# A change to a kernel

A Trainium2 kernel in raw Bass. Each change is traced through the code before it is run; then its result is given, and at the end why.

## The kernel

This version passes the check below. Parts that the changes do not touch are left out, as marked.

~~~python
from contextlib import ExitStack
import concourse.bass as bass
from concourse import mybir
ALU = mybir.AluOpType
ACT = mybir.ActivationFunctionType
F32 = mybir.dt.float32
AX_X = mybir.AxisListType.X
NT = 32
NP = 16
SMALL = 2.0 ** -40
NBK = 8
NEG = -1000000000.0
MAGIC = 12582912.0
RW = 128
HALF = 14
PARTS = ((0, HALF), (HALF, NT))
SLOTS = [2 * (b - a) + 7 for a, b in PARTS]
NS = sum(SLOTS)
GROUPS = [(c, min(4, end - c)) for start, end in ((0, SLOTS[0]), (SLOTS[0], NS)) for c in range(start, end, 4)]
# ... lines 20 to 25 stand in the diff
RANGE = 3 * PARTN
HALF3 = 16
RW3 = 257
PARTS3 = ((0, HALF3), (HALF3, NT))
# ... lines 30 to 33 left out
NG3 = len(GROUPS3)
NO3 = 8
GROUP3_OF = {c + j: g for g, (c, n) in enumerate(GROUPS3) for j in range(n)}
SQ = ["L0q", "L0k", "L0v", "L0o", "L2q", "L2k", "L2v", "L2o", "q0", "q0r", "q1", "q1r", "k0", "k0r", "k1", "k1r",
      "va", "vt", "o3", "ffn3"]
# ... lines 39 to 45 stand in the diff
    def __init__(self, sem, by, counts):
        self.sem, self.by, self.up = sem, by, (sem, by)
        self.first, total = {}, 0
# ... lines 49 to 51 left out
    def at(self, stage, i):
        return self.by * (self.first[stage] + i + 1)
class Eng:
    def __init__(self, e, own):
        self.e, self.own, self.n, self.met, self.prev = e, own, 0, {}, None
    def wait_ge(self, sig, stage, i):
        if i >= 0 and self.met.get(sig.sem.name, 0) < sig.at(stage, i):
            self.met[sig.sem.name] = sig.at(stage, i)
            self.e.wait_ge(sig.sem, sig.at(stage, i))
    def after(self, n):
        if self.met.get(self.own.name, 0) < n:
            self.met[self.own.name] = n
            self.e.wait_ge(self.own, n)
    def tick(self, ins):
        ins.then_inc(self.own, 1)
        self.n += 1
        return self.n
# ... lines 69 to 72 left out
    def raises(self, ins, sig, stage, i):
        ins.then_inc(*sig.up)
        self.prev = (sig.sem, sig.at(stage, i))
    def step(self, f, *a, **k):
        self.after(self.n)
        return self.tick(f(*a, **k))
def build(nc, x, ctx_in, mask, wsq, rows, consts, wq2, w1a, w2a, w1b, w2b, b1, b2, upw, dnw, out):
    with ExitStack() as es:
        def sb(name, shape, dt=F32):
            return es.enter_context(nc.sbuf_tensor(name, shape, dt))
        def psum(name, n):
            return es.enter_context(nc.psum_tensor(name, [128, n], F32))
        def sig(name, by=1, **counts):
            return Sig(es.enter_context(nc.semaphore(name)), by, counts)
        V, S, G, T = nc.vector, nc.scalar, nc.gpsimd, nc.tensor
        rows3 = sb("rows3", [128, NT, RW3])
        XA, X = rows3[:, :, 0:128], rows3[:, :, 128:256]
# ... lines 90 to 96 left out
        K = {"ident": k_ident[:, :]}
        for names, tile_ in ((SMALLS, k_small), (WIDES, k_wide)):
            at = 0
# ... lines 100 to 102 left out
        at = sum(CST[n] for n in SMALLS)
        C = k_small[:, at:at + len(COL)]
        M = k_small[:, at + len(COL):at + len(COL) + 8 * len(SM)].rearrange("p (n e) -> p n e", e=8)
        zero = sb("zero", [128, 8 * RW + 1])
# ... lines 107 to 116 left out
        uni = sb("uni", [128, 12288])
        Qx = sb("Qx", [128, 2048])
# ... lines 119 to 125 left out
        gb2 = sb("gb2", [128, 1024])
# ... lines 127 to 155 left out
        su = [uni[:, 8192 + 128 * i:8320 + 128 * i] for i in range(9)]
# ... lines 157 to 161 left out
        rt = sb("rt", [128, 3400])
        rts = sb("rts", [128, 64])
        trash = sb("trash", [128, 64])
        gaps, gaps1 = sb("gaps", [128, NT]), sb("gaps1", [128, NT])
        etF = [sb(f"etF{i}", [128, 48], mybir.dt.int32) for i in range(2)]
# ... lines 167 to 175 stand in the diff
        idxT = sb("idxT", [128, NG3, 4], mybir.dt.uint32)
        idxS = sb("idxS", [128, NT, 2], mybir.dt.uint32)
        idxG = sb("idxG", [128, NT, 2], mybir.dt.uint32)
# ... lines 179 to 181 left out
        b0, b1p, b2p = psum("b0", 512), psum("b1", 512), psum("b2", 512)
# ... lines 183 to 187 left out
        ident, ones, tri = K["ident"], K["ones"], K["tri"]
# ... lines 189 to 207 left out
        ld_ctx = [sig(f"ld_ctx{q}", 16, su=1) for q in range(4)]
        ld_wa, ld_rows, ld_rest = sig("ld_wa", 16, su=1), sig("ld_rows", 16, su=1), sig("ld_rest", 16, su=2)
# ... lines 210 to 223 stand in the diff
        s_eo, s_exp, s_zero = sig("s_eo", su=1), sig("s_exp", su=1), sig("s_zero", su=2)
        s_tr, s_cc, s_bv, s_bo = sig("s_tr", su=8), sig("s_cc", su=8), sig("s_bv", su=1), sig("s_bo", su=1)
# ... lines 226 to 234 left out
        b_Kx, b_Vc, b_xr = (sig(n, A0=NP, A1=NP, A2=NP) for n in ("b_Kx", "b_Vc", "b_xr"))
# ... lines 236 to 242 left out
        c_xb, c_ks, c_qs, c_Vt, c_Vc, c_y, c_ve2, c_rs2, c_N, c_Nc, c_Z, c_xz = (
            sig(n, A3=NP) for n in ("c_xb", "c_ks", "c_qs", "c_Vt", "c_Vc", "c_y", "c_ve2", "c_rs2", "c_N", "c_Nc", "c_Z", "c_xz"))
        c_K, c_rk, c_Q, c_rq, c_Kx = (sig(n, A3=2 * NP) for n in ("c_K", "c_rk", "c_Q", "c_rq", "c_Kx"))
# ... lines 246 to 257 stand in the diff
        f_dn, f_yo = sig("f_dn", F0=NS, F1=16, F3=NS3), sig("f_yo", F0=NGF, F1=16, F3=NG3)
        q_nm, q_z, q_ab, q_out, q_Y, q_xr = (sig(n, F2=NBK) for n in ("q_nm", "q_z", "q_ab", "q_out", "q_Y", "q_xr"))
        n_fx, n_xs, n_nx = (sig(n, F3=NP) for n in ("n_fx", "n_xs", "n_nx"))
        n_tab, n_ht, n_hcA, n_hcV = sig("n_tab", F0=2, F3=2), sig("n_ht", F3=NS3), sig("n_hcA", F3=NS3 // 2), sig("n_hcV", F3=NS3 - NS3 // 2)
        own = {n: es.enter_context(nc.semaphore(n + "_own")) for n in ("sp", "pool", "act", "dve", "pe")}
        KINDS = {"A0": 0, "A1": 1, "A2": 2, "A3": 3}
        NEXT = {"A0": "F0", "A1": "F1", "A2": "F2", "A3": "F3"}
        def sp_setup(q):
            q.e.dma_start(ident[:, :], consts["ident"]).then_inc(*ld_id.up)
# ... lines 267 to 272 left out
            q.e.dma_start(k_wide[:, :], consts["wide"]).then_inc(*ld_rest.up)
            q.e.dma_start(W[:, 4:len(SQ), :], wsq[:, 4:len(SQ), :]).then_inc(*ld_rest.up)
            for i in range(1, 4):
                q.e.dma_start(cin[:, 8 * i:8 * i + 8, :], cv[:, 8 * i:8 * i + 8, :]).then_inc(*ld_ctx[i].up)
# ... lines 277 to 284 stand in the diff
            q.e.dma_start(SP["F1"][1][0:128, :], zero[:, 0:128]).then_inc(*zeroed.up)
            q.e.dma_start(SP["F3"][0].rearrange("(p r) d -> p r d", p=128),
                          zero[:, 8 * RW + 1 - RW3:8 * RW + 1].unsqueeze(1).to_broadcast([128, NS3, RW3])).then_inc(*zeroed.up)
        def sp_values(q, v):
            q.wait_ge(b_Vc, "A1", v - 4)
            for h in range(2):
                q.e.dma_start(values_of(v)[64 * h:64 * h + 64], cvk[:, 4 * v:4 * v + 4, :]).then_inc(*ld_v[v % 4].up)
        def sp_weights(q, L, wa, wb, dst2):
            for e in range(8):
                q.e.dma_start(W1[:, e, :], wa[e]).then_inc(*ld_w[e].up)
# ... lines 295 to 302 stand in the diff
            o = uni[:, 9216 + 512 * (i % 2):][:, 0:128 * n]
            q.wait_ge(f_yo, L, i)
# ... lines 305 to 314 stand in the diff
                q.wait_ge(f_et, L, i - 4)
                q.e.dma_start(ring1(i), SP[L][0][8192 + RANGE * i:8192 + RANGE * (i + 1), :].rearrange("(p c) d -> p c d", c=3)
                              ).then_inc(*fetched[i % 4].up)
            for i in range(16):
                to = SP[L][1][128 + RANGE * i:128 + RANGE * (i + 1), :]
                q.wait_ge(f_yo, L, i)
                q.e.dma_start(to.rearrange("(c p) d -> p c d", c=3) if i < 8 else to.rearrange("(p c) d -> p c d", c=3),
# ... lines 322 to 337 stand in the diff
                q.wait_ge(scat[h], L, PARTS3[h][1] - PARTS3[h][0] - 1)
                sp_fetch(q, L, g, *GROUPS3[g])
# ... lines 340 to 342 left out
            for i in range(NO3):
                q.wait_ge(sent[i], L, sum(n for _, n in GROUPS3[i::NO3]) - 1)
        def sp_program(e):
            q = Eng(e, own["sp"])
            sp_setup(q)
# ... lines 348 to 356 stand in the diff
            q.e.dma_start(B1[:, :, :], b1).then_inc(*ld_bias.up)
            q.e.dma_start(b2r[:, :, :], b2.unsqueeze(0).to_broadcast([128, 8, 128])).then_inc(*ld_bias.up)
            sp_rows(q, "F1")
            sp_sparse(q, "F1")
            q.e.dma_start(big2[:, 0:2048].rearrange("p (t k) -> p t k", t=NT), mv_).then_inc(*ld_mask.up)
            q.wait_ge(m_rs, "F2", NBK - 1)
# ... lines 363 to 369 stand in the diff
        def values_of(v):
# ... lines 371 to 379 stand in the diff
        def rows1(i):
            return uni[0:PARTN, 7168 + 512 * (i % 2):7552 + 512 * (i % 2)].rearrange("p (c d) -> p c d", c=3)
        def ring_of(L, i, n):
            wide = RW3 if L == "F3" else RW
            return uni[:, 4 * wide * (i % 4):][:, 0:wide * n].rearrange("p (c d) -> p c d", c=n)
# ... lines 385 to 400 left out
        def xT_of(g):
            return uni[:, 8192 + 512 * (g % 2):][:, 0:512]
        def part_of(c):
            return int(c >= SLOTS[0])
# ... lines 405 to 410 stand in the diff
        def places1(h):
            t0, t1 = PARTS1[h]
            at = 8192 if h == 0 else PARTN * (t0 - PARTS1[0][1])
            return uni[:, at:at + PARTN * (t1 - t0)].rearrange("p (t n) -> p t n", n=PARTN)
# ... lines 415 to 446 left out
        def pe_sums(p):
# ... lines 448 to 453 left out
            T.transpose(bS[:, 640:768], su[5], ident[:, :]).then_inc(*s_sums.up)
        def pe_ranks(p, L, h):
            o, n = ranks_at(h)
            both = rt[:, 640:640 + n]
            if h == 0:
                p.wait_ge(b_Vc, "A0", HALF // 2 + 5)
# ... lines 460 to 465 stand in the diff
            def turn(g):
                c, n = GROUPS[g]
                pe_turn(p, L, g, n)
            def up(c):
# ... lines 470 to 476 left out
                ins.then_inc(*f_up.up)
            def down(c):
# ... lines 479 to 481 left out
                p.wait_ge(f_yo, L, g - 2)
# ... lines 483 to 486 left out
            p.wait_ge(b_xr, "A0", NP - 1)
# ... lines 488 to 490 left out
            for i in range(NS + 2):
                if i < NS:
# ... lines 493 to 497 left out
                    if i == SLOTS[0]:
                        turn(GA)
                    if i == GROUPS[g][0] + 1 and g + 1 < NGF and g + 1 != GA:
                        turn(g + 1)
# ... lines 502 to 507 stand in the diff
            kind, F = KINDS[L], NEXT[L]
# ... lines 509 to 521 left out
            def QK(v):
# ... lines 523 to 528 left out
                T.matmul(b1p[:, 256:512], w_(f"L{kind}q"), pxT[v % 2], start=True, stop=True).then_inc(*b_QK.up)
            def VP(v):
                rhs = w_(f"L{kind}v")
                p.wait_ge(b_Vc, L, v - 1)
# ... lines 533 to 596 left out
            def XT(t):
# ... lines 598 to 600 left out
                T.transpose(b7[:, 288:416], XA[:, t, 0:128], ident[:, :]).then_inc(*t_xT.up)
            def LG(t):
                p.wait_ge(t_xc, F, t)
                T.matmul(b7[:, 416 + 8 * (t % 2):424 + 8 * (t % 2)], xT1[t % 2][:, :], sm(f"r{kind}"), start=True, stop=True).then_inc(*t_lg.up)
            for s in range(-2, NT + (9 if kind < 2 else 5)):
# ... lines 606 to 632 left out
                    AV(s - 2)
                if s % 2 == 0 and pair(s // 2 + 1):
# ... lines 635 to 640 stand in the diff
                    for g in LATER[s]:
                        pe_context(p, g)
        def pe_cross(p, L):
# ... lines 644 to 651 left out
            def KR(v, g):
# ... lines 653 to 657 left out
                T.matmul(b1p[:, 256:512], w_(f"k{g}r"), keys, start=True, stop=True).then_inc(*c_K.up)
            def QR(v, g):
# ... lines 660 to 663 left out
                T.matmul(b1p[:, 256:512], w_(f"q{g}r"), xxT[v % 2], start=True, stop=True).then_inc(*c_Q.up)
# ... lines 665 to 774 left out
        def pe_centre(p, L, t, seen):
# ... lines 776 to 778 left out
            T.transpose(b7[:, 288:416], XA[:, t, :], ident[:, :]).then_inc(*t_xT.up)
# ... lines 780 to 782 left out
        def pe_ranks3(p, L, h):
            o, n = ranks3_at(h)
            picks = rt[:, 640:640 + n]
            if h == 0:
                p.wait_ge(c_rq, "A3", 2 * NP - 1)
            p.wait_ge(f_oh, L, h)
            T.matmul(o[:, 0:n], ones[:, :], picks, start=True, stop=True)
# ... lines 790 to 796 stand in the diff
            ins.then_inc(*f_et.up)
        def pe_ranks1(p, L, h):
# ... lines 799 to 801 left out
            p.wait_ge(f_oh, L, 2 * h)
            T.matmul(counts, ones[:, :], picks, start=True, stop=True)
            T.matmul(before, tri[:, :], picks, start=True, stop=True).then_inc(*f_rk.up)
        def pe_table1(p, L, h):
            t0, t1 = PARTS1[h]
            p.wait_ge(f_oh, L, 2 * h + 1)
            for t in range(t0, t1):
                ins = T.matmul(table1(h), place1(t), expert1(t), start=t == t0, stop=t == t1 - 1)
            if h == len(PARTS1) - 1:
                ins.then_inc(*f_rk.up)
        def pe_sparse(p, L):
            def turn(i):
                if i < 8:
                    p.wait_ge(gathered[i], L, 2)
                else:
                    p.wait_ge(fetched[i % 4], L, (i - 8) // 4)
# ... lines 818 to 820 left out
                ins.then_inc(*f_et.up)
# ... lines 822 to 877 left out
        def pe_nearest(p, L):
            xT3 = [turned3(i) for i in range(2)]
            _, hm, hT = zip(*(hidden3(i) for i in range(3)))
# ... lines 881 to 959 left out
        def act_pairs(a, L, after):
            kind, F = KINDS[L], NEXT[L]
# ... lines 962 to 1249 left out
        def act_nearest(a, L):
            gs, _, hT = zip(*(hidden3(i) for i in range(3)))
# ... lines 1252 to 1333 left out
            d.tick(V.tensor_scalar(dec[:, :], K["dist"], col("td"), -1.0, ALU.mult, ALU.mult))
            d.step(V.tensor_tensor, eo[:, 0:2], K["jm"][:, 0:2], K["jm"][:, 2:4], ALU.add)
# ... lines 1336 to 1359 left out
            d.tick(V.tensor_scalar(trash[:, :], K["DS"][:, 0:64], K["DG"], None, ALU.add))
            d.tick(V.tensor_scalar(token, K["chunk"][:, 0:NT], 128.0, K["DG"], ALU.mult, ALU.add))
            for i in range(4):
                d.tick(V.memset(lnq[i][:, 2:6:3], 1e-5))
            d.tick(V.tensor_scalar(cbias[:, :], K["causal"], 1.0, None, ALU.subtract))
            d.tick(V.tensor_copy(km16t[:, 0:1], K["km16"][:, 0:1]))
# ... lines 1366 to 1368 left out
            d.step(V.tensor_scalar, km16t[:, 1:2], K["km16"][:, 1:2], ratio[:, 2:3], None, ALU.mult)
# ... lines 1370 to 1382 left out
        def dve_combine(d, F, v):
            for c in choices_of(F, 2 * v):
# ... lines 1385 to 1391 stand in the diff
                        d.tick(ins)
            ins.then_inc(*b_cb.up)
        def dve_first(d, t):
            d.wait_ge(gathered[t % 8], "F1", 3 + t // 8)
            V.scalar_tensor_tensor(X[:, t, :], gb[t % 8], gt[:, t, 0:1], X[:, t, :], ALU.mult, ALU.add).then_inc(*f_c0.up)
        def dve_route(d, L, h):
            t0, t1 = PARTS[h]
            nt = t1 - t0
            n = 8 * nt
            at = [0]
# ... lines 1402 to 1407 left out
            w_, rk, to = take(320)[:, 0:2 * n], take(160)[:, 0:n], take(160)[:, 0:n]
            pos = take(40)[:, 0:2 * nt]
# ... lines 1410 to 1418 left out
            def wide_(a):
                return a.to_broadcast([128, nt, 8])
            def over(a):
# ... lines 1422 to 1428 stand in the diff
                yield go(V.tensor_tensor, by(q_), by(q_), over(sm("revi")), ALU.mult)
                yield go(V.tensor_reduce, code, by(q_), AX_X, ALU.max)
                yield go(V.tensor_tensor, oh3[:, :, 8 * c:8 * c + 8], by(q_), wide_(code), ALU.is_equal)
                if c == 0:
                    yield go(V.scalar_tensor_tensor, by(lg2), oh3[:, :, 0:8], -1e30, lg, ALU.mult, ALU.add)
# ... lines 1434 to 1440 stand in the diff
            k = 0
            for st in (1, 2, 4, 8, 16):
                if st < nt:
# ... lines 1444 to 1454 left out
            yield go(V.tensor_tensor, by(to), by(rk), over(at_), ALU.add)
            if h:
                yield go(V.tensor_tensor, by(rk), by(rk), over(carry_), ALU.add)
# ... lines 1458 to 1466 stand in the diff
            yield go(V.tensor_scalar, ch, ch, 7.0, None, ALU.min)
# ... lines 1468 to 1471 left out
            V.tensor_scalar(idxG[:, t0:t1, :].rearrange("p t c -> p (t c)"), pos, -8064.0, K["DG"], ALU.add, ALU.max).then_inc(*f_gt.up)
# ... lines 1473 to 1475 left out
            if h == 0:
                yield go(V.tensor_tensor, gap, m2, m1, ALU.subtract)
            else:
# ... lines 1479 to 1484 stand in the diff
                    return
        def dve_choices(d, L, route, then):
            def down(g):
                c, n = GROUPS[g]
                y = YB[g % 2][:, 0:128 * n].rearrange("p (c d) -> p c d", c=n)
                o = uni[:, 9216 + 512 * (g % 2):][:, 0:128 * n].rearrange("p (c d) -> p c d", c=n)
                d.wait_ge(f_dn, L, c + n - 1)
                if g >= 2:
# ... lines 1493 to 1500 stand in the diff
                    d.step(V.reciprocal, gt[:, :, 0:1], gaps1[:, :].unsqueeze(2))
                    d.step(V.tensor_tensor, gt[:, :, 1:2], gt[:, :, 0:1], gaps[:, :].unsqueeze(2), ALU.mult)
# ... lines 1503 to 1514 left out
        def dve_pairs(d, L, pending=None, route=None):
            kind, F = KINDS[L], NEXT[L]
# ... lines 1517 to 1625 left out
            def NM(w):
                m = fm[w % 4]
                d.wait_ge(t_rs, F, w)
                V.scalar_tensor_tensor(m[:, 8:10], fmq[w % 4][:, 0:4:3], -1.0, m[:, 6:8], ALU.mult, ALU.mult).then_inc(*t_nm.up)
            def LC(w):
                lg = lgS[:, 16 * w:16 * w + 16]
                d.wait_ge(t_lg, F, 2 * w + 1)
# ... lines 1633 to 1638 left out
            for s in range(-6, NT + (9 if kind < 2 else 7)):
# ... lines 1640 to 1658 left out
                    MA(s - 7)
                if s % 2 == 0 and kind < 2 and pair(s // 2 - 3):
# ... lines 1661 to 1666 stand in the diff
                            advance(part, 8)
                if kind == 1 and s == PARTS1[0][1] + 16:
# ... lines 1669 to 1808 left out
        def dve_route3(d, L, h):
            t0, t1 = PARTS3[h]
            nt = t1 - t0
# ... lines 1812 to 1822 left out
            def over(a):
                return a.unsqueeze(1).to_broadcast([128, nt, 8])
# ... lines 1825 to 1866 left out
        def dve_route1(d, L, h):
            t0, t1 = PARTS1[h]
            nt = t1 - t0
            n, wd = 8 * nt, 16 * nt
            last = h == len(PARTS1) - 1
            lg2, q_, oh, w_, rk, to = rt[:, 0:n], rt[:, 128:128 + n], *(rt[:, i:i + wd] for i in (256, 512, 768, 1024))
            pos = rt[:, 1280:1280 + 2 * nt]
# ... lines 1874 to 1880 left out
            def over(a):
                return a.unsqueeze(1).to_broadcast([128, nt, a.shape[1]])
# ... lines 1883 to 1910 left out
            yield go(V.tensor_tensor, by(to, 16), by(rk, 16), over(K["e1"][:, :]), ALU.add)
# ... lines 1912 to 1918 left out
            V.tensor_tensor(idxS[:, t0:t1, :].rearrange("p t c -> p (t c)"), pos, trash[:, 2 * t0:2 * t1], ALU.max).then_inc(*f_is.up)
            yield False
            d.after(d.n)
            V.tensor_scalar(idxG[:, t0:t1, :].rearrange("p t c -> p (t c)"), pos, -8064.0, K["DG"], ALU.add, ALU.max).then_inc(*f_gt.up)
            yield False
            if last:
                d.wait_ge(f_rk, L, 3)
                yield go(V.tensor_reduce, tabF[0:PARTN, :].unsqueeze(2), bS[0:PARTN, 0:72].rearrange("p (h k) -> p k h", h=3), AX_X, ALU.add)
                d.after(d.n)
                V.tensor_copy(tabI[0:PARTN, :], tabF[0:PARTN, :]).then_inc(*f_gt.up)
# ... lines 1929 to 1936 left out
            else:
                d.after(d.n)
                V.tensor_tensor(gaps[:, t0:t1].unsqueeze(2), m2, m1, ALU.subtract).then_inc(*f_ls.up)
                yield True
        def dve_table1(d, L, h):
            t0, t1 = PARTS1[h]
            nt = t1 - t0
            pos = rt[:, 1280:1280 + 2 * nt].rearrange("p (t c) -> p t c", c=2)[:, :, 0:1]
# ... lines 1945 to 1959 stand in the diff
            def up(i):
# ... lines 1961 to 1964 left out
                for j in (0, 2):
                    d.wait_ge(f_up, L, 4 * i + j)
                    V.tensor_scalar(h[:, j, 0:RANGE], HB[j][:, 0:RANGE], B1[:, e, j:j + 1], 0.0, ALU.add, ALU.max).then_inc(*f_hV.up)
            def down(i):
                y = YB[i % 2][0:PARTN, 0:384].rearrange("p (c d) -> p c d", c=3)
                d.wait_ge(f_dn, L, i)
                if i >= 2:
                    d.wait_ge(stored[i % 2], L, i // 2 - 1)
                V.tensor_tensor(rows1(i), y, b2r[0:PARTN, i % 8, :].unsqueeze(1).to_broadcast([PARTN, 3, 128]), ALU.add).then_inc(*f_yo.up)
# ... lines 1974 to 1987 left out
        def dve_qlin(d, L, after):
            def blk(t):
                return t.rearrange("p (n k) -> p n k", k=32)
            def over(t):
                return t.unsqueeze(2).to_broadcast([128, 16, 32])
# ... lines 1993 to 2098 left out
        def dve_program(e):
# ... lines 2100 to 2112 left out
            first = dve_route3(d, "F3", 0)
# ... lines 2114 to 2124 left out
        def pool_moments(g, F, B):
            mb = mvb[B]
            g.wait_ge(m_ve, F, B)
            g.alone()
            g.raises(G.tensor_tensor(mb[:, 12:16], mb[:, 8:12], sm("nh")[:, 0:4], ALU.pow), m_rs, F, B)
        def pool_gather(g, L, stage, t):
            v, i = t // 2, t % 2
            rows_ = SP[L][1][0:128 * (SLOTS[0] + 1), :] if L == "F0" and t < HALF else SP[L][1]
            g.wait_ge(b_cb, stage, v - 2)
            if L == "F1":
                g.wait_ge(f_c0, L, EARLY - 1)
            for c in choices_of(L, t):
                n = 4 * (v % 2) + 2 * c + i
                G.indirect_dma_start(gb[n], None, rows_,
                                     bass.IndirectOffsetOnAxis(ap=idxG[:, t, c:c + 1], axis=0)).then_inc(*gathered[n].up)
        def pool_pairs(g, L, after, pending=None):
            kind, F = KINDS[L], NEXT[L]
            after()
            if kind == 0:
                for i in range(3):
# ... lines 2145 to 2147 left out
                    g.step(G.memset, v5[0:64, :, :, 0, 8:9], 1.0)
                    g.after(g.n)
# ... lines 2150 to 2156 stand in the diff
                m = lnp[v % 4]
                g.wait_ge(b_ve, L, v)
# ... lines 2159 to 2188 left out
            def RM(w):
                m = fm[w % 4]
                g.wait_ge(t_ve, F, w)
                g.alone()
                g.raises(G.tensor_tensor(m[:, 6:8], fmq[w % 4][:, 6:8], sm("nh")[:, 0:2], ALU.pow), t_rs, F, w)
            for s in range(-9, NT + 7):
                if pending == "F0" and s + 9 == HALF:
                    for i in range(2):
                        g.wait_ge(stored[i], pending, NGF // 2 - 1)
                if pending and tile(s + 9) and not (pending == "F0" and s + 9 < HALF):
# ... lines 2199 to 2207 left out
                    pool_moments(g, NEXT[L], (s - 7) // 4)
                if s % 2 == 0 and kind < 2 and pair(s // 2 - 3):
# ... lines 2210 to 2218 stand in the diff
        def pool_cross(g, L):
            g.wait_ge(b_AV, "A2", NT - 1)
# ... lines 2221 to 2276 left out
            for s in range(-8, NT + 9):
# ... lines 2278 to 2293 left out
                if s in EARLY3:
# ... lines 2295 to 2319 stand in the diff
                    for t in range(2 * i + 16, 2 * i + 18):
                        pool_scatter(g, L, t, 1, 2)
                g.wait_ge(f_et, L, i - 4)
                for j in range(3):
                    G.indirect_dma_start(ring1(i)[:, j, :], None, rows_of_tokens,
                                         bass.IndirectOffsetOnAxis(ap=tabI[0:PARTN, 3 * i + j:3 * i + j + 1], axis=0)).then_inc(*gathered[i].up)
            for i in range(2):
                g.wait_ge(stored[i], L, 3)
            for t in range(EARLY):
                g.wait_ge(f_c0, L, t - 8)
                G.indirect_dma_start(gb[t % 8], None, SP[L][1][0:128 + 8 * RANGE, :],
                                     bass.IndirectOffsetOnAxis(ap=idxG[:, t, 0:1], axis=0)).then_inc(*gathered[t % 8].up)
        def pool_nearest(g, L):
            to = out.rearrange("b s d -> (b s) d")
            for i in range(NG3):
# ... lines 2335 to 2337 left out
                g.wait_ge(f_yo, L, i)
# ... lines 2339 to 2341 left out
        def pool_program(e):
# ... lines 2343 to 2347 left out
            pool_pairs(g, "A2", lambda: g.wait_ge(f_yo, "F1", 15), "F1")
# ... lines 2349 to 2352 left out
        def _(e):
            sp_program(e)
        @block.gpsimd
        def _(e):
            pool_program(e)
        @block.scalar
        def _(e):
            act_program(e)
        @block.vector
        def _(e):
            dve_program(e)
        @block.tensor
        def _(e):
            pe_program(e)
def kernel(**inp):
# ... lines 2368 to 2391 left out
    wide = np.broadcast_to
# ... lines 2393 to 2404 left out
    cst = {
# ... lines 2406 to 2408 left out
        "causal": (np.arange(64)[None, :] <= (p % 64)[:, None]).astype(f),
        "km8": ((p % 32)[:, None] // 8 == np.arange(4)[None, :]).astype(f),
# ... lines 2411 to 2417 stand in the diff
    }
# ... lines 2419 to 2436 left out
~~~

## The check

Each version is built for the chip and then run in the instruction-level simulator with its race detector on. The run must end, and the outputs must be finite and agree with the reference within bounds. A version can fail by a data race, a semaphore race, a deadlock, NaN or inf, wrong values, a read of memory that it has not written, or a refusal by the build. The simulator fills memory that was never written with NaN and refuses most reads of bytes that still belong to an earlier tile.

## Change 1, to the kernel above

~~~diff
--- before.py
+++ after.py
@@ -20,6 +20,7 @@
 GA = -(-SLOTS[0] // 4)
 NGF = len(GROUPS)
 GROUP_OF = {c + j: g for g, (c, n) in enumerate(GROUPS) for j in range(n)}
+RING0 = [sum(n for _, n in GROUPS[i::4]) for i in range(4)] + [0] * 4
 PARTS1 = ((0, 16), (16, 24), (24, NT))
 EARLY = 24
 PARTN = 112
@@ -39,7 +40,7 @@
 COL = ["bq0", "bk0", "q0", "q0r", "q1", "q1r", "k0", "k0r", "k1", "k1r", "gamma", "beta", "gf", "td", "bv0c"]
 ROW = ["bv0", "bo0", "bv3", "bo3", "bffn3", "b2ffn", "scale3"]
 SM = ["r0", "r1", "c3", "gb", "revi", "nh"]
-CST = {"ident": 128, "ones": 128, "tri": 128, "cos": 128, "sin": 128, "dist": 64, "causal": 64, "km8": 4, "km16": 2, "jm": 4, "DS": 128, "DG": 1, "e1": 16, "chunk": 48, "places": 112}
+CST = {"ident": 128, "ones": 128, "tri": 128, "cos": 128, "sin": 128, "dist": 64, "causal": 64, "km8": 4, "km16": 2, "jm": 4, "DS": 128, "DG": 1, "e1": 16, "chunk": 48, "places": 128}
 SMALLS = ["dist", "causal", "km8", "km16", "jm", "DG", "e1"]
 WIDES = ["ones", "tri", "cos", "sin", "DS", "chunk", "places"]
 class Sig:
@@ -167,9 +168,11 @@
         carry = sb("carry", [128, 16])
         nx = sb("nx", [128, NT])
         ids = sb("ids", [128, NT])
+        spare = sb("spare", [128, 128])
+        tab0 = [sb(f"tab0_{h}", [128, SLOTS[h]], mybir.dt.uint32) for h in range(2)]
         tabF, tabI = sb("tabF", [128, 24]), sb("tabI", [128, 24], mybir.dt.uint32)
         SP = {}
-        SP["F0"] = (nc.dram_tensor("F0_xbuf", (128 * NS + 8192, RW), F32).ap(), nc.dram_tensor("F0_ybuf", (128 * NS + 128, 128), F32).ap())
+        SP["F0"] = (nc.dram_tensor("F0_rows", (128 * NT, RW), F32).ap(), nc.dram_tensor("F0_ybuf", (128 * NS + 128, 128), F32).ap())
         SP["F1"] = (nc.dram_tensor("F1_xbuf", (8192 + 16 * RANGE, RW), F32).ap(), nc.dram_tensor("F1_ybuf", (128 + 16 * RANGE, 128), F32).ap())
         rows_of_tokens = nc.dram_tensor("F1_rows", (128 * NT, 128), F32).ap()
         SP["F3"] = (nc.dram_tensor("F3_xbuf", (128 * NS3, RW3), F32).ap(),)
@@ -210,14 +213,14 @@
         ld_x = [sig(f"ld_x{q}", 16, A0=1) for q in range(4)]
         ld_mask = sig("ld_mask", 16, A2=1)
         ld_bias = sig("ld_bias", 16, F1=2)
-        laid = sig("laid", 16, F1=NP)
+        laid = [sig(f"laid{h}", 16, F0=(b - a) // 2, F1=(NP, 0)[h]) for h, (a, b) in enumerate(PARTS)]
         ld_w = [sig(f"ld_w{e}", 16, F0=2, F1=2, F3=2) for e in range(8)]
         ld_v = [sig(f"ld_v{i}", 16, A1=8) for i in range(4)]
-        zeroed = sig("zeroed", 16, su=5)
-        scat = [sig(f"scat{h}", 16, F0=2 * (b - a), F1=(0, NT)[h], F3=PARTS3[h][1] - PARTS3[h][0]) for h, (a, b) in enumerate(PARTS)]
-        fetched = [sig(f"fetched{i}", 16, F0=NGF // 4, F1=2, F3=NG3 // 4) for i in range(4)]
+        zeroed = sig("zeroed", 16, su=4)
+        scat = [sig(f"scat{h}", 16, F1=(0, NT)[h], F3=PARTS3[h][1] - PARTS3[h][0]) for h, (a, b) in enumerate(PARTS)]
+        fetched = [sig(f"fetched{i}", 16, F1=2, F3=NG3 // 4) for i in range(4)]
         stored = [sig(f"stored{i}", 16, F0=NGF // 2, F1=8) for i in range(2)]
-        gathered = [sig(f"gathered{i}", 16, F0=8, F1=3 + EARLY // 8 + (8 if i % 4 >= 2 else (NT - EARLY) // 4),
+        gathered = [sig(f"gathered{i}", 16, F0=8 + RING0[i], F1=3 + EARLY // 8 + (8 if i % 4 >= 2 else (NT - EARLY) // 4),
                        F3=sum(n for _, n in GROUPS3[i::NO3])) for i in range(NO3)]
         sent = gathered
         f_c0 = sig("f_c0", F1=EARLY)
@@ -246,12 +249,12 @@
         m_ve, m_rs = (sig(n, F2=NBK) for n in ("m_ve", "m_rs"))
         f_xn, f_xT, f_xc = (sig(n, F2=NBK) for n in ("f_xn", "f_xT", "f_xc"))
         f_ls, f_le = sig("f_ls", F0=1, F1=1), sig("f_le", F0=1, F1=1)
-        f_oh, f_rk = sig("f_oh", F0=2, F1=6, F3=2), sig("f_rk", F0=2, F1=4, F3=2)
+        f_oh, f_rk = sig("f_oh", F0=2, F1=6, F3=2), sig("f_rk", F0=4, F1=4, F3=2)
         f_rc = sig("f_rc", F0=2, F1=3, F3=2)
         f_wc = sig("f_wc", F0=NS)
         t_ve, t_rs, t_nm, t_xn, t_lc = (sig(n, F0=NP, F1=NP, F3=NP) for n in ("t_ve", "t_rs", "t_nm", "t_xn", "t_lc"))
         t_xT, t_xc, t_lg = (sig(n, F0=NT, F1=NT, F3=NT) for n in ("t_xT", "t_xc", "t_lg"))
-        f_is, f_gt = sig("f_is", F0=2, F1=3, F3=2), sig("f_gt", F0=2, F1=4)
+        f_is, f_gt = sig("f_is", F0=2, F1=3, F3=2), sig("f_gt", F0=4, F1=4)
         f_et, f_ec = sig("f_et", F0=NGF, F1=16, F3=NG3), sig("f_ec", F0=NGF, F1=16, F3=NG3)
         f_up = sig("f_up", F0=NS, F1=64, F3=NS3)
         f_hA, f_hV = sig("f_hA", F0=NS, F1=32, F3=NS3), sig("f_hV", F1=32, F3=NS3)
@@ -277,8 +280,6 @@
             for i in range(1, 4):
                 q.e.dma_start(X[:, 8 * i:8 * i + 8, :], xv[:, 8 * i:8 * i + 8, :]).then_inc(*ld_x[i].up)
             q.wait_ge(s_zero, "su", 1)
-            q.e.dma_start(SP["F0"][0][8192:128 * NS + 8192, :].rearrange("(p r c) d -> p r (c d)", p=128, c=6),
-                          zero[:, 0:6 * RW].unsqueeze(1).to_broadcast([128, NS // 6, 6 * RW])).then_inc(*zeroed.up)
             q.e.dma_start(SP["F0"][1][0:128, :], zero[:, 0:128]).then_inc(*zeroed.up)
             q.e.dma_start(SP["F1"][0][8192 + 8 * RANGE:8192 + 16 * RANGE, :].rearrange("(p r) d -> p r d", p=128),
                           zero[:, 0:128].unsqueeze(1).to_broadcast([128, 21, 128])).then_inc(*zeroed.up)
@@ -295,8 +296,7 @@
                 q.e.dma_start(dst2[:, e], wb[e].rearrange("(c p) d -> p c d", p=128)).then_inc(*ld_w[e].up)
         def sp_fetch(q, L, i, c, n):
             ring = ring_of(L, i, n)
-            q.wait_ge(f_yo if L == "F3" else f_et, L, i - 4)
-            c += 64 * int(L == "F0")
+            q.wait_ge(f_yo, L, i - 4)
             q.e.dma_start(ring,
                           SP[L][0][128 * c:128 * (c + n), :].rearrange("(c p) d -> p c d", p=128)).then_inc(*fetched[i % 4].up)
         def sp_store(q, L, i, c, n):
@@ -305,10 +305,11 @@
             q.e.dma_start(SP[L][1][128 * (c + 1):128 * (c + 1 + n), :].rearrange("(c p) d -> p c d", p=128),
                           o.rearrange("p (c d) -> p c d", c=n)).then_inc(*stored[i % 2].up)
         def sp_rows(q, L):
+            to = SP[L][0] if L == "F0" else rows_of_tokens
             for w in range(NP):
                 q.wait_ge(t_xn, L, w)
-                q.e.dma_start(rows_of_tokens[256 * w:256 * w + 256, :].rearrange("(i p) d -> p i d", p=128),
-                              XA[:, 2 * w:2 * w + 2, :]).then_inc(*laid.up)
+                q.e.dma_start(to[256 * w:256 * w + 256, :].rearrange("(i p) d -> p i d", p=128),
+                              XA[:, 2 * w:2 * w + 2, :]).then_inc(*laid[int(L == "F0" and 2 * w >= HALF)].up)
         def sp_sparse(q, L):
             def fetch(i):
                 q.wait_ge(scat[1], L, NT - 1)
@@ -322,16 +323,6 @@
                               rows1(i)).then_inc(*stored[i % 2].up)
                 if 8 <= i + 3 < 16:
                     fetch(i + 3)
-        def sp_choices(q, L):
-            def fetch(g):
-                q.wait_ge(scat[int(g >= GA)], L, 2 * (PARTS[g >= GA][1] - PARTS[g >= GA][0]) - 1)
-                sp_fetch(q, L, g, *GROUPS[g])
-            for g in range(3):
-                fetch(g)
-            for g in range(NGF):
-                if g + 3 < NGF:
-                    fetch(g + 3)
-                sp_store(q, L, g, *GROUPS[g])
         def sp_nearest(q, L):
             def fetch(g):
                 h = int(g >= GA3)
@@ -348,9 +339,12 @@
             q.wait_ge(s_wc, "su", 0)
             q.wait_ge(s_cc, "su", 7)
             sp_weights(q, "F0", w1a, w2a, W2)
+            sp_rows(q, "F0")
+            q.wait_ge(f_rk, "F0", 1)
             for v in range(4):
                 sp_values(q, v)
-            sp_choices(q, "F0")
+            for g in range(NGF):
+                sp_store(q, "F0", g, *GROUPS[g])
             sp_weights(q, "F1", w1b, w2b, W2)
             for v in range(4, NP):
                 sp_values(q, v)
@@ -363,7 +357,6 @@
             sp_weights(q, "F3", upw, dnw, W2n)
             sp_nearest(q, "F3")
         EARLY1 = {29: (0, 3), 30: (3, 6), 31: (6, 9), 33: (9, 11), 35: (11, 12)}
-        EARLY0 = {27: (0, 3), 28: (3, 6), 29: (6, 9), 30: (9, 12), 32: (12, 18), 34: (18, 21), 36: (21, 2 * HALF)}
         EARLY3 = {29: (0, 5), 30: (5, 8), 31: (8, 10), 32: (10, 12), 33: (12, 14), 34: (14, 15), 35: (15, HALF3)}
         NORMED, SIZES = {16: 0, 18: 1, 27: 2, 30: 3, 35: 4}, {22: 0, 26: 1, 32: 2}
         LATER = {0: (2, 3), 1: (4, 5, 6, 7)}
@@ -371,9 +364,9 @@
             return uni[:, 10240 + 512 * (v % 4):10752 + 512 * (v % 4)].rearrange("p (n d) -> p n d", n=4)
         def choices_of(F, t):
             return (1,) if F == "F1" and t < EARLY else (0, 1)
-        def fetch_of(F, v, c):
+        def fetch_of(F, v, c, i):
             if F == "F0":
-                return v // 2
+                return RING0[4 * (v % 2) + 2 * c + i] + v // 2
             return 3 + EARLY // 8 + (v // 2 if c else (v - EARLY // 2) // 2)
         def ring1(i):
             return uni[0:PARTN, 9728 + 512 * (i % 4):10112 + 512 * (i % 4)].rearrange("p (c d) -> p c d", c=3)
@@ -405,6 +398,15 @@
         def ranks1_at(h):
             n = 16 * (PARTS1[h][1] - PARTS1[h][0])
             return b1p[:, 0:n], b1p[:, n:2 * n], n
+        def place0(h, k):
+            if h == 0:
+                return uni[:, 8192 + 128 * k:8320 + 128 * k]
+            return uni[:, 2048 + 128 * k:2176 + 128 * k] if k < 24 else Qx[:, 128 * (k - 24):128 * (k - 23)]
+        def slot0(h, k):
+            at = SLOTS[h] * k
+            return gb2[:, at:at + SLOTS[h]] if h == 0 or k < 22 else rt[:, 2708 + SLOTS[h] * (k - 22):][:, 0:SLOTS[h]]
+        def table0(h):
+            return (b2p, b1p)[h][:, 0:SLOTS[h]]
         def place1(t):
             at = 8192 + PARTN * t if t < PARTS1[0][1] else PARTN * (t - PARTS1[0][1])
             return uni[:, at:at + PARTN]
@@ -460,6 +462,15 @@
             p.wait_ge(f_oh, L, h)
             T.matmul(o[:, 0:n], ones[:, :], both, start=True, stop=True)
             T.matmul(o[:, n:2 * n], tri[:, :], both, start=True, stop=True).then_inc(*f_rk.up)
+        def pe_table0(p, L, h, a, b):
+            last = 2 * (PARTS[h][1] - PARTS[h][0]) - 1
+            if h == 0:
+                p.wait_ge(b_Vc, "A0", NP - 1)
+            p.wait_ge(f_is, L, h)
+            for k in range(a, b):
+                ins = T.matmul(table0(h), place0(h, k), slot0(h, k), start=k == 0, stop=k == last)
+            if b > last:
+                ins.then_inc(*f_rk.up)
         def pe_choices(p, L):
             HB3 = [b2p, bS[:, 0:512], bS[:, 512:1024]]
             expert = {}
@@ -502,6 +513,8 @@
                     up(i)
                 if i == 6:
                     pe_ranks(p, L, 1)
+                if 16 <= i < 28:
+                    pe_table0(p, L, 1, 3 * (i - 16), 3 * (i - 15))
                 if i >= 2:
                     down(i - 2)
         def pe_pairs(p, L, after):
@@ -635,6 +648,8 @@
                     QK(s // 2 + 1)
                 if s % 2 == 0 and kind != 1 and pair(s // 2 - 2):
                     OTr(s // 2 - 2)
+                if kind == 0 and 33 <= s < 37:
+                    pe_table0(p, "F0", 0, 7 * (s - 33), 7 * (s - 32))
                 if kind == 0 and s == -2:
                     pe_sums(p)
                 if kind == 0 and s in LATER:
@@ -790,7 +805,10 @@
             T.matmul(o[:, n:2 * n], tri[:, :], picks, start=True, stop=True).then_inc(*f_rk.up)
         def pe_turn(p, L, i, n):
             ring = ring_of(L, i, n)
-            p.wait_ge(fetched[i % 4], L, i // 4)
+            if L == "F0":
+                p.wait_ge(gathered[i % 4], L, sum(m for _, m in GROUPS[i % 4:i + 1:4]) - 1)
+            else:
+                p.wait_ge(fetched[i % 4], L, i // 4)
             p.wait_ge(f_ec, L, i - 1)
             for j in range(n):
                 ins = T.transpose(b0[:, 128 * j:128 * j + 128], ring[:, j, 0:128], ident[:, :])
@@ -1385,7 +1403,7 @@
                 for i in range(2):
                     n = 4 * (v % 2) + 2 * c + i
                     x_ = X[:, 2 * v + i, :]
-                    d.wait_ge(gathered[n], F, fetch_of(F, v, c))
+                    d.wait_ge(gathered[n], F, fetch_of(F, v, c, i))
                     d.after(d.n - 1 if c and 0 in choices_of(F, 2 * v) else d.n)
                     ins = V.scalar_tensor_tensor(x_, gb[n], gt[:, 2 * v + i, c:c + 1], x_, ALU.mult, ALU.add)
                     if c == 0 or i == 0:
@@ -1422,7 +1440,7 @@
                 return a.unsqueeze(1).to_broadcast([128, nt, 8])
             lg = by(lgS[:, 8 * t0:8 * t1])
             d.wait_ge(t_lc, "F0", t1 // 2 - 1)
-            d.wait_ge(f_rk, L, h - 1)
+            d.wait_ge(f_rk, L, 2 * h - 1)
             for c, (src, m) in enumerate(((lg, m1), (by(lg2), m2))):
                 yield go(V.tensor_reduce, m, src, AX_X, ALU.max)
                 yield go(V.tensor_tensor, by(q_), src, wide_(m), ALU.is_equal)
@@ -1434,7 +1452,7 @@
             d.after(d.n)
             V.tensor_tensor(by(both), oh3[:, :, 0:8], oh3[:, :, 8:16], ALU.add).then_inc(*f_oh.up)
             yield True
-            d.wait_ge(f_rk, L, h)
+            d.wait_ge(f_rk, L, 2 * h)
             V.tensor_copy(pre[0][:, 128:128 + 2 * n], ranks_at(h)[0]).then_inc(*f_rc.up)
             d.wait_ge(f_rc, L, h)
             yield False
@@ -1458,9 +1476,6 @@
             yield go(V.scalar_tensor_tensor, to, rk, 1281.0, to, ALU.is_lt, ALU.mult)
             yield go(V.tensor_tensor, w4, oh4, by(to).unsqueeze(2).to_broadcast([128, nt, 2, 8]), ALU.mult)
             yield go(V.tensor_reduce, pos.unsqueeze(2), by(w_), AX_X, ALU.add)
-            d.after(d.n)
-            V.tensor_tensor(idxS[:, t0:t1, :].rearrange("p t c -> p (t c)"), pos, trash[:, 2 * t0:2 * t1], ALU.max).then_inc(*f_is.up)
-            yield False
             yield go(V.tensor_tensor, ct.rearrange("p (c e) -> p c e", e=8), cum[0][:, 8:16].unsqueeze(1).to_broadcast([128, 48, 8]),
                      K["chunk"][:, :].unsqueeze(2).to_broadcast([128, 48, 8]), ALU.is_le)
             yield go(V.tensor_reduce, ch.unsqueeze(2), ct.rearrange("p (c e) -> p c e", e=8), AX_X, ALU.add)
@@ -1479,6 +1494,40 @@
                 d.after(d.n)
                 V.tensor_tensor(gap, m2, m1, ALU.subtract).then_inc(*f_ls.up)
                 yield True
+        def dve_table0(d, L, h):
+            t0, t1 = PARTS[h]
+            n, ns = 2 * (t1 - t0), SLOTS[h]
+            first = 8192.0 + 128.0 * SLOTS[0] * h
+            pos = rt[:, 1440:1440 + n]
+            low, slot = spare[:, 0:n], spare[:, 64:64 + n]
+            go = d.step
+            def over(a, m):
+                return a.unsqueeze(1).to_broadcast([128, m, a.shape[1]])
+            if h == 0:
+                yield go(V.tensor_scalar, ids[:, :], K["chunk"][:, 0:NT], 128.0, K["DG"], ALU.mult, ALU.add)
+            yield go(V.tensor_scalar, low, pos, 1.0 / 128.0, 0.5 / 128.0 - 0.5 - first / 128.0, ALU.mult, ALU.add)
+            yield go(V.tensor_scalar, slot, low, MAGIC, MAGIC, ALU.add, ALU.subtract)
+            yield go(V.scalar_tensor_tensor, low, slot, -128.0, pos, ALU.mult, ALU.add)
+            if h:
+                yield go(V.tensor_scalar, low, low, 8192.0 - first, None, ALU.add)
+            for a, b, to in ((0, n, gb2),) if h == 0 else ((0, 22, gb2), (22, n, rt[:, 2708:3400])):
+                at = to[:, 0:ns * (b - a)]
+                yield go(V.tensor_tensor, at.rearrange("p (k n) -> p k n", n=ns), slot[:, a:b].unsqueeze(2).to_broadcast([128, b - a, ns]),
+                         over(K["chunk"][:, 0:ns], b - a), ALU.is_equal)
+                yield go(V.tensor_tensor, at.rearrange("p (t n) -> p t n", n=2 * ns), at.rearrange("p (t n) -> p t n", n=2 * ns),
+                         ids[:, t0 + a // 2:t0 + b // 2].unsqueeze(2).to_broadcast([128, (b - a) // 2, 2 * ns]), ALU.mult)
+            for a, b, to in ((0, n, uni[:, 8192:11776]),) if h == 0 else ((0, 24, uni[:, 2048:5120]), (24, n, Qx[:, 0:1536])):
+                d.after(d.n)
+                ins = V.tensor_tensor(to.rearrange("p (k n) -> p k n", n=128), low[:, a:b].unsqueeze(2).to_broadcast([128, b - a, 128]),
+                                      over(K["places"][:, :], b - a), ALU.is_equal)
+                if b < n:
+                    d.tick(ins)
+                else:
+                    ins.then_inc(*f_is.up)
+                yield False
+        def dve_tokens0(d, L, h):
+            d.wait_ge(f_rk, L, 2 * h + 1)
+            V.tensor_copy(tab0[h][:, :], table0(h)).then_inc(*f_gt.up)
         def advance(route, k):
             for i in range(k):
                 if next(route, True) is True:
@@ -1493,8 +1542,16 @@
                     d.wait_ge(stored[g % 2], L, g // 2 - 1)
                 V.tensor_copy(o, y).then_inc(*f_yo.up)
             d.wait_ge(b_xr, "A0", NP - 1)
+            spread = dve_table0(d, L, 1)
             for i in range(NS + 3):
                 advance(route, 10)
+                if i == 10:
+                    for step in route:
+                        pass
+                if 10 <= i < 16:
+                    advance(spread, 2)
+                if i == 29:
+                    dve_tokens0(d, L, 1)
                 if i == 12:
                     d.wait_ge(f_le, L, 0)
                     d.step(V.tensor_scalar, gaps1[:, :], gaps[:, :], 1.0, None, ALU.add)
@@ -1661,6 +1718,13 @@
                     MV(s // 2 - 3)
                 if kind == 0 and s > HALF + 8:
                     advance(route, 8)
+                if kind == 0 and s == 33:
+                    for step in route:
+                        pass
+                    for step in dve_table0(d, F, 0):
+                        pass
+                if kind == 0 and s == 37:
+                    dve_tokens0(d, F, 0)
                 if kind == 1:
                     for part, (start, stop) in zip(route, PARTS1):
                         if s > stop + 8 and s != PARTS1[1][1] + 11:
@@ -1945,15 +2009,13 @@
             slot, low = (rt[:, i:i + nt].unsqueeze(2) for i in (1360, 1376))
             at = rt[:, 2628 + 24 * t0:2628 + 24 * t1].rearrange("p (t k) -> p t k", k=24)
             go = d.step
-            if h == 0:
-                yield go(V.tensor_scalar, ids[:, :], K["chunk"][:, 0:NT], 128.0, K["DG"], ALU.mult, ALU.add)
             yield go(V.tensor_scalar, low, pos, 1.0 / PARTN, 0.5 / PARTN - 0.5 - 8192.0 / PARTN, ALU.mult, ALU.add)
             yield go(V.tensor_scalar, slot, low, MAGIC, MAGIC, ALU.add, ALU.subtract)
             yield go(V.scalar_tensor_tensor, low, slot, -float(PARTN), pos, ALU.mult, ALU.add)
             yield go(V.tensor_tensor, at, slot.to_broadcast([128, nt, 24]), K["chunk"][:, 0:24].unsqueeze(1).to_broadcast([128, nt, 24]), ALU.is_equal)
             yield go(V.tensor_tensor, at, at, ids[:, t0:t1].unsqueeze(2).to_broadcast([128, nt, 24]), ALU.mult)
             d.after(d.n)
-            V.tensor_tensor(places1(h), low.to_broadcast([128, nt, PARTN]), K["places"][:, :].unsqueeze(1).to_broadcast([128, nt, PARTN]),
+            V.tensor_tensor(places1(h), low.to_broadcast([128, nt, PARTN]), K["places"][:, 0:PARTN].unsqueeze(1).to_broadcast([128, nt, PARTN]),
                             ALU.is_equal).then_inc(*f_oh.up)
             yield False
         def dve_sparse(d, L, route):
@@ -2150,7 +2212,7 @@
                     g.raises(G.memset(v5[64:128, :, :, 1, 8:9], 1.0), b_vi, L, i)
                 g.wait_ge(ld_small, "su", 0)
             if pending == "F1":
-                g.wait_ge(zeroed, "su", 4)
+                g.wait_ge(zeroed, "su", 3)
                 for i in range(2):
                     g.wait_ge(stored[i], pending, 7)
             def RS(v):
@@ -2210,9 +2272,6 @@
                     RM(s // 2 - 3)
                 if tile(s):
                     SB(s)
-                if kind == 0 and s in EARLY0:
-                    for t in range(*EARLY0[s]):
-                        pool_scatter(g, "F0", t // 2, t % 2, 0)
                 if kind == 1 and s in EARLY1:
                     for t in range(*EARLY1[s]):
                         pool_scatter(g, "F1", t, 1, 0)
@@ -2295,25 +2354,33 @@
                     for t in range(*EARLY3[s]):
                         pool_scatter(g, "F3", t, 0, 0)
         def pool_scatter(g, L, t, c, h):
-            g.wait_ge(zeroed, "su", 4)
+            g.wait_ge(zeroed, "su", 3)
             g.wait_ge(f_is, L, h)
             G.indirect_dma_start(SP[L][0], bass.IndirectOffsetOnAxis(ap=idxS[:, t, c:c + 1], axis=0),
                                  rows3[:, t, :] if L == "F3" else XA[:, t, :], None).then_inc(*scat[c if L == "F1" else h].up)
         def pool_choices(g, L):
-            for t in range(HALF, NT):
-                for c in range(2):
-                    g.wait_ge(f_up, L, 2 * (t - HALF) + c - 4)
-                    pool_scatter(g, L, t, c, 1)
-            for i in (GA - 2, GA - 1):
-                g.wait_ge(stored[i % 2], L, i // 2)
-            g.wait_ge(f_gt, L, 1)
-            for t in range(HALF):
-                pool_gather(g, L, "A1", t)
+            g.wait_ge(zeroed, "su", 3)
+            for i, (c, n) in enumerate(GROUPS):
+                h = int(i >= GA)
+                g.wait_ge(laid[h], L, (PARTS[h][1] - PARTS[h][0]) // 2 - 1)
+                g.wait_ge(f_gt, L, 2 * h + 1)
+                g.wait_ge(f_et, L, i - 4)
+                for j in range(n):
+                    k = c + j - SLOTS[0] * h
+                    G.indirect_dma_start(ring_of(L, i, n)[:, j, :], None, SP[L][0][0:128 * PARTS[h][1], :],
+                                         bass.IndirectOffsetOnAxis(ap=tab0[h][:, k:k + 1], axis=0)).then_inc(*gathered[i % 4].up)
+                v = i - GA - 4
+                if v == 0:
+                    for k in (GA - 2, GA - 1):
+                        g.wait_ge(stored[k % 2], L, k // 2)
+                if 0 <= v < HALF // 2:
+                    for t in (2 * v, 2 * v + 1):
+                        pool_gather(g, L, "A1", t)
         def pool_sparse(g, L):
             for h, t0, t1 in ((0, 12, 16), (1, 16, 24)):
                 for t in range(t0, t1):
                     pool_scatter(g, L, t, 1, h)
-            g.wait_ge(laid, L, NP - 1)
+            g.wait_ge(laid[0], L, NP - 1)
             g.wait_ge(f_gt, L, 3)
             for i in range(8):
                 if i >= 4:
@@ -2411,7 +2478,7 @@
         "jm": (p[:, None] // 32 == np.arange(4)[None, :]).astype(f),
         "DS": (np.arange(128) // 2 * 128 + np.arange(128) % 2 * 4096)[None, :].repeat(128, 0).astype(f),
         "chunk": wide(np.arange(48).astype(f), (128, 48)),
-        "places": wide((8192 + np.arange(PARTN)).astype(f), (128, PARTN)),
+        "places": wide((8192 + np.arange(128)).astype(f), (128, 128)),
         "DG": p[:, None].astype(f),
         "e1": wide((8192 + RANGE * np.arange(16)).astype(f), (128, 16)),
         "km16": ((p % 32)[:, None] // 16 == np.arange(2)[None, :]).astype(f),
~~~

### Trace

1. Hunks in order.
 - `RING0` is new, and `places` grows from 112 to 128 columns.
 - `spare` and `tab0` are new SBUF buffers. F0's expanded buffer becomes `F0_rows`.
 - `laid` becomes two semaphores. `zeroed` drops to 4. `scat` and `fetched` lose F0. `gathered` F0 becomes `8 + RING0[i]`. `f_rk` and `f_gt` F0 go to 4.
 - SP: the F0 zero fill is removed, `sp_rows` serves F0, and `sp_choices` is removed with only its stores kept.
 - `EARLY0` is removed. `fetch_of` gains `i` and the `RING0` offset.
 - `place0`, `slot0`, `table0` and `pe_table0` are new, on `uni`, `Qx`, `gb2`, `rt` and PSUM `b2p`/`b1p`.
 - `pe_turn` waits on `gathered` for F0.
 - DVE: the route's `idxS` write is removed; `dve_table0` and `dve_tokens0` are added.
 - Pool: F0 scatters go; `pool_choices` gathers ring groups and, between them, the `A1` gathers.

2. Constants. HALF=14 gives SLOTS = [35, 43], NS=78 and GA=9. The second part has 11 groups, so NGF=20. Groups 8 and 19 hold 3 slots, the others 4. RING0 is 4+4+3+4+4=19, then 20, 20, and 4+4+4+4+3=19, which totals 78, followed by four zeros.

3. Do the `zeroed` counts match? One of five fills is gone. `su=4` and the waits at index 3 both mean 64. The F0 read side now takes rows from `F0_rows`, which `sp_rows` writes in full (16 writes of 256 rows = 4096 = 128*NT). `laid[0]` gets w=0..6, 7 increments; `laid[1]` gets 9. Pool waits at index 6 or 8, so the counts agree.

4. `f_rk` in F0: ranks(0), table(0), ranks(1), table(1). The waits at `2 * h - 1`, `2 * h` and `2 * h + 1` follow that order. SP's `q.wait_ge(f_rk, "F0", 1)` holds back the loads into `uni` 10240 and up until table 0 has read its `place0` tiles at 8192..11776.

5. Does the table fit its buffers? h=0 uses 28*35=980 of `gb2`'s 1024. h=1 uses 22*43=946 there, and 14*43=602 of `rt` from 2708, ending at 3310 of 3400. Places for h=1 use `uni` 2048..5120 and 12*128=1536 of `Qx`. F0's ring covers `uni` 0..2047, so it does not meet them. The three DVE writers name the same ranges as the PE readers.

6. Table arithmetic. `low` = pos/128 plus an offset, rounded with MAGIC, gives the slot. For h=1 `first` is 8192+4480; the remainder is corrected by `8192.0 - first`, so it lands in the values of `places`, 8192..8319. A trash position of 0 gives a negative slot that matches no chunk column. `ids` is built at h=0 and kept, so removing it from `dve_table1` leaves F1 served.

7. f_gt in F0: route 0, tokens 0, route 1, tokens 1. Pool waits at `2 * h + 1`, index 1 then 3. DVE issues tokens 1 at i=29, after PE finishes its table pieces at i=27. Group 9 is first turned by PE at i=35. Whether hidden `down` scheduling lets both loops reach there cannot be read in full; nothing printed stops it.

8. Now Pool's loop in `pool_choices`. Trips i=0..8 issue 35 gathers using `tab0[0]`, with `g.wait_ge(f_et, L, i - 4)` guarding ring reuse. Trips 9..12 use `tab0[1]`. At i=13, `v = i - GA - 4` is 0, so after group 13 come the `A1` gathers t=0,1, raising `gathered[0..3]` once each. At i=14, v=1 raises `gathered[4..7]`. At i=15, v=2.

9. What must happen before v=2 is issued? `pool_gather` begins with `g.wait_ge(b_cb, stage, v - 2)`, which is `b_cb` A1 index 0: the first combine. `wait_ge` skips negative indices, so v=0 and v=1 passed and v=2 waits. The printed increment of `b_cb` is at the end of `dve_combine`.

10. What does combine v=0 need? It runs `d.wait_ge(gathered[n], F, fetch_of(F, v, c, i))`. For c=0, i=0: n=0, `RING0[0] + 0` = 19, so index 19, which is 20 completions on `gathered[0]` (320 if F0 is its first stage, as its counts list).

11. How many has Pool issued on `gathered[0]` by i=15? Groups 0, 4, 8 and 12 give 4+4+3+4=15, plus the v=0 gather: 16. The missing four are group 16, issued at trip i=16 on the same Pool stream, behind the stalled wait. `gathered[1]` likewise has 16+1=17 against 21 needed.

12. Does anything else feed `gathered` in F0? `sent` is the same list but is used in F3. SP raises `laid`, `stored` and `ld_*`. No printed line adds to it. The position of the `dve_combine` call is in lines left out, but its own wait needs group 16 wherever it sits. A combine of v=1 issued first would escape, since `RING0[4..7]` is 0, but DVE would still need v=0 for the next index.

13. So Pool waits at trip 15 for the combine, and the combine waits for trip 16. PE's `turn(16)` waits on `gathered[0]` for 19 and has 16, so it could not pass either. The former code issued no ring fetch from Pool, and its `A1` gathers were the last part of `pool_choices`, so the same `b_cb` wait there held up no later group.

14. A second fault sits on the same semaphores. `pe_turn` for group 14 waits `gathered[2]` for 4*4=16. Before group 14, 12+1 completions are issued (the v=0 gather with c=1), so 16 is reached with one of group 14's four gathers outstanding. The Trainium skill's DMA page warns that a count shared by DMAs in flight can be filled by another's completions. Groups 12 and 13 share the exposure: `A1` gathers may finish before their last rows. This could be reported as a semaphore race, or as PE reading `ring_of` while it is written.

15. Ranking. The stall at Pool trip 15 follows from counts alone and occurs on every schedule. The early-met wait depends on completion timing or on how the detector treats it, though it comes at turns 12 to 14, just ahead of the stall in time. The certain one is the hang, so a deadlock is the forecast, with a semaphore race as the main alternative.

Verdict before the run: it deadlocks (chance of passing: 4 in 100).

### Result

The version failed with a semaphore race.

~~~text
SemaphoreRace: PE (I-15346) waits for semaphore $142 gathered3 >= 192, which can be met by Pool (I-822) (incremented it to 144), Pool (I-825) (incremented it to 160), Pool (I-828) (incremented it to 176), Pool (I-831) (incremented it to 192) and also by Pool (I-825) (incremented it to 160), Pool (I-828) (incremented it to 176), Pool (I-831) (incremented it to 192), Pool (I-871) (incremented it to 208): on hardware the wait may pass after either.
~~~

## Trying a fix

Step 14 found the race. Here PE's wait for 192 on gathered3 is group 11's, Pool I-822 to I-831 are its four gathers, and I-871, reaching 208, is likely tile 1's A1 gather, ordered only behind f_et 9. Ring groups need separate semaphores; steps 9 to 13 require later b_cb waits.

~~~diff
--- before.py
+++ after.py
@@ -219,7 +219,7 @@
         zeroed = sig("zeroed", 16, su=4)
         scat = [sig(f"scat{h}", 16, F1=(0, NT)[h], F3=PARTS3[h][1] - PARTS3[h][0]) for h, (a, b) in enumerate(PARTS)]
-        fetched = [sig(f"fetched{i}", 16, F1=2, F3=NG3 // 4) for i in range(4)]
+        fetched = [sig(f"fetched{i}", 16, F0=RING0[i], F1=2, F3=NG3 // 4) for i in range(4)]
         stored = [sig(f"stored{i}", 16, F0=NGF // 2, F1=8) for i in range(2)]
-        gathered = [sig(f"gathered{i}", 16, F0=8 + RING0[i], F1=3 + EARLY // 8 + (8 if i % 4 >= 2 else (NT - EARLY) // 4),
+        gathered = [sig(f"gathered{i}", 16, F0=8, F1=3 + EARLY // 8 + (8 if i % 4 >= 2 else (NT - EARLY) // 4),
                        F3=sum(n for _, n in GROUPS3[i::NO3])) for i in range(NO3)]
         sent = gathered
@@ -367,5 +367,5 @@
         def fetch_of(F, v, c, i):
             if F == "F0":
-                return RING0[4 * (v % 2) + 2 * c + i] + v // 2
+                return v // 2
             return 3 + EARLY // 8 + (v // 2 if c else (v - EARLY // 2) // 2)
         def ring1(i):
@@ -807,5 +807,5 @@
             ring = ring_of(L, i, n)
             if L == "F0":
-                p.wait_ge(gathered[i % 4], L, sum(m for _, m in GROUPS[i % 4:i + 1:4]) - 1)
+                p.wait_ge(fetched[i % 4], L, sum(m for _, m in GROUPS[i % 4:i + 1:4]) - 1)
             else:
                 p.wait_ge(fetched[i % 4], L, i // 4)
@@ -2369,12 +2369,14 @@
                     k = c + j - SLOTS[0] * h
                     G.indirect_dma_start(ring_of(L, i, n)[:, j, :], None, SP[L][0][0:128 * PARTS[h][1], :],
-                                         bass.IndirectOffsetOnAxis(ap=tab0[h][:, k:k + 1], axis=0)).then_inc(*gathered[i % 4].up)
+                                         bass.IndirectOffsetOnAxis(ap=tab0[h][:, k:k + 1], axis=0)).then_inc(*fetched[i % 4].up)
                 v = i - GA - 4
                 if v == 0:
                     for k in (GA - 2, GA - 1):
                         g.wait_ge(stored[k % 2], L, k // 2)
-                if 0 <= v < HALF // 2:
+                if 0 <= v < 2:
                     for t in (2 * v, 2 * v + 1):
                         pool_gather(g, L, "A1", t)
+            for t in range(4, HALF):
+                pool_gather(g, L, "A1", t)
         def pool_sparse(g, L):
             for h, t0, t1 in ((0, 12, 16), (1, 16, 24)):
~~~

Group i + 4 raises fetched only behind f_et i, so no gather races with a PE wait, and A1 gathers alone raise gathered. The two A1 pairs without a b_cb wait stay interleaved; the others follow group 19. The main risk is a left-out combine placed before PE turns group 15, which would deadlock. Sharing fetched between Pool in F0 and SP later is a smaller one. Chance of passing: 62 in 100.

The patched version stopped with an error in the simulator.

~~~text
RuntimeError: Attempt to update semaphore #133 fetched0 but it's being used by a software dma
~~~

### A second try, on top of the first

The race on gathered3 no longer shows, but the first patch fell short. It let Pool's indirect gathers raise fetched in F0, although SP's sp_fetch and sp_sparse raise the same four semaphores in F3 and F1. The simulator refuses fetched0 (#133) there: a semaphore in use by a software DMA may not also be raised by SP's hardware DMA. The F0 ring needs four semaphores that only Pool raises. To keep the total unchanged, SP's later fetches can reuse ld_v: sp_values, also on SP, raises it 8 times each for A1, and the F1 fetches come only after scat[1], whose scatters follow A1's use of the values. So ld_v gains the F1 and F3 counts, fetched becomes its second name, and ringed serves F0.

~~~diff
--- before.py
+++ after.py
@@ -216,8 +216,9 @@
         laid = [sig(f"laid{h}", 16, F0=(b - a) // 2, F1=(NP, 0)[h]) for h, (a, b) in enumerate(PARTS)]
         ld_w = [sig(f"ld_w{e}", 16, F0=2, F1=2, F3=2) for e in range(8)]
-        ld_v = [sig(f"ld_v{i}", 16, A1=8) for i in range(4)]
+        ld_v = [sig(f"ld_v{i}", 16, A1=8, F1=2, F3=NG3 // 4) for i in range(4)]
         zeroed = sig("zeroed", 16, su=4)
         scat = [sig(f"scat{h}", 16, F1=(0, NT)[h], F3=PARTS3[h][1] - PARTS3[h][0]) for h, (a, b) in enumerate(PARTS)]
-        fetched = [sig(f"fetched{i}", 16, F0=RING0[i], F1=2, F3=NG3 // 4) for i in range(4)]
+        fetched = ld_v
+        ringed = [sig(f"ringed{i}", 16, F0=RING0[i]) for i in range(4)]
         stored = [sig(f"stored{i}", 16, F0=NGF // 2, F1=8) for i in range(2)]
         gathered = [sig(f"gathered{i}", 16, F0=8, F1=3 + EARLY // 8 + (8 if i % 4 >= 2 else (NT - EARLY) // 4),
@@ -807,5 +808,5 @@
             ring = ring_of(L, i, n)
             if L == "F0":
-                p.wait_ge(fetched[i % 4], L, sum(m for _, m in GROUPS[i % 4:i + 1:4]) - 1)
+                p.wait_ge(ringed[i % 4], L, sum(m for _, m in GROUPS[i % 4:i + 1:4]) - 1)
             else:
                 p.wait_ge(fetched[i % 4], L, i // 4)
@@ -2369,5 +2370,5 @@
                     k = c + j - SLOTS[0] * h
                     G.indirect_dma_start(ring_of(L, i, n)[:, j, :], None, SP[L][0][0:128 * PARTS[h][1], :],
-                                         bass.IndirectOffsetOnAxis(ap=tab0[h][:, k:k + 1], axis=0)).then_inc(*fetched[i % 4].up)
+                                         bass.IndirectOffsetOnAxis(ap=tab0[h][:, k:k + 1], axis=0)).then_inc(*ringed[i % 4].up)
                 v = i - GA - 4
                 if v == 0:
~~~

Pool alone raises ringed and SP alone raises ld_v, so the two kinds of DMA no longer meet, and the number of semaphores stays the same. Index offsets follow from the stage counts: 8 for A1, then 2 for F1. The remaining risks are a left-out raise of ld_v, a combine that needs its A1 gather earlier, or a later fault in F1 that the error hid. Chance of passing: 70 in 100.

The patched version passed the check.

The pass confirms separate counts: only the ring gathers raise `ringed`, so no `A1` gather can meet a ring wait. It was not run on a chip. One statement was false. "ordered only behind f_et 9": the `stored` waits place turn 10 first too. Another, "require later b_cb waits", is not shown by steps 9 to 13: once `fetch_of` returns `v // 2`, the `gathered` waits of combine 0 count no ring group. Whether DVE reaches combine 0 before it has finished the last ring group stands in left-out lines. Deferring tiles 4 to 13 therefore rests on those lines, and it gives up the interleaving of these tiles.

## Why change 1 failed

The deciding rule is in the first message: different increments must not be able to meet one wait. Before the change SP's ring fetches raised `fetched`, each behind `f_et` i - 4, and only `A1` gathers raised `gathered` in F0. The Trainium skill's DMA page says DMAs in flight on one semaphore can fill each other's count, so on a chip PE could transpose rows that have not landed (not run). The first try's run adds a rule: a semaphore used by a software DMA may not be updated by another kind.

The trace in hindsight. Step 15 went wrong. It noted that the shared count "comes at turns 12 to 14, just ahead of the stall in time", yet ranked the stall first because it is certain. The race checker judges ordering rather than luck, so an unordered increment is just as certain to be reported, and PE reaches it earlier.

Step 14 had the mechanism but began at group 12. It did not ask which earlier turns Pool's waits had already placed before the first `A1` gathers. Checking each turn against `g.wait_ge(f_et, L, i - 4)` shows that only turns up to 9 are forced by group 13's wait. The `stored` waits add turn 10, since `turn(10)` runs at i=36 before `down(34)`. Turn 11 runs at i=40 and stays open. The range "turns 12 to 14" in step 15 also ends too early: turn 15 waits for 16 on `gathered[3]`, where 12+1 completions are issued before group 15, so it has the fault that step 14 found for group 14.

The hang of steps 8 to 13 does follow from the printed counts, but it was not run, since the race stopped the simulator first. In the patched version its cause is gone: `fetch_of` again returns `v // 2`, and no ring gather raises `gathered`. The patched version also issues the gathers that wait for `b_cb` after the last ring group.

To carry over. When DMAs of a second purpose are put on a semaphore that already counts another stream, check for each wait that every increment it does not count is ordered after the wait, or after the increments that it counts. Rank an unordered one by where its wait stands in the program. When they are moved to another semaphore, check also that the same kind of DMA raises it throughout.
